# A change to a kernel

A Trainium2 kernel in raw Bass. Each change is traced through the code before it is run; then its result is given, and at the end why.

## The inputs

The reference program's inputs, by name, type and shape:

~~~text
x: float32 [32, 128, 128]
cond_512: float32 [32, 64]
itok_BxS_0_999: int32 [32, 128]
itok_BxS_0_4: int32 [32, 128]
cond_64: float32 [32, 64]
fside_Bx32_0: float32 [32, 32]
mask_BxS_ik0: int32 [32, 128]
L0_cond_k_aff_w: float32 [128, 64]
L0_cond_k_aff_b: float32 [128]
L0_cond_k_w: float32 [128, 128]
L0_cond_k_b: float32 [128]
L0_cond_o_aff_w: float32 [128, 64]
L0_cond_o_aff_b: float32 [128]
L0_cond_o_w: float32 [128, 128]
L0_cond_o_b: float32 [128]
L0_ffn_sim_matrix: float32 [128, 16]
L0_ffn_gates: float32 [16]
L0_ffn_q_proj: float32 [16, 128, 128]
L0_ffn_k_proj: float32 [16, 128, 128]
L0_ffn_v_proj: float32 [16, 128, 128]
L0_ffn_o_proj: float32 [16, 128, 128]
L1_cond_pw_g: float32 [125, 128]
L1_cond_pw_b: float32 [125, 128]
L1_cond_cp_g: float32 [5, 128]
L1_cond_cp_b: float32 [5, 128]
L1_cond_tm_g: float32 [5, 128]
L1_cond_tm_b: float32 [5, 128]
L1_cond_ms_g: float32 [3, 128]
L1_cond_ms_b: float32 [3, 128]
L1_cond_mem_W1: float32 [64, 128]
L1_cond_mem_b1: float32 [128]
L1_cond_mem_W2: float32 [128, 128]
L1_cond_mem_b2: float32 [128]
L1_cond_mem_g: float32 [128]
L1_cond_mem_be: float32 [128]
L1_cond_noi_W1: float32 [64, 128]
L1_cond_noi_b1: float32 [128]
L1_cond_noi_W2: float32 [128, 128]
L1_cond_noi_b2: float32 [128]
L1_cond_noi_g: float32 [128]
L1_cond_noi_be: float32 [128]
L1_cond_res_W1: float32 [32, 128]
L1_cond_res_b1: float32 [128]
L1_cond_res_W2: float32 [128, 128]
L1_cond_res_b2: float32 [128]
L1_cond_res_g: float32 [128]
L1_cond_res_be: float32 [128]
L1_cond_int_W1: float32 [768, 128]
L1_cond_int_b1: float32 [128]
L1_cond_int_W2: float32 [128, 128]
L1_cond_int_b2: float32 [128]
L1_cond_int_g: float32 [128]
L1_cond_int_be: float32 [128]
L1_cond_aw: float32 [6]
L1_ffn_router_w: float32 [8, 128]
L1_ffn_w_gate: float32 [8, 256, 128]
L1_ffn_w_up: float32 [8, 256, 128]
L1_ffn_w_down: float32 [8, 128, 256]
~~~

## The kernel

This version passes the check below. Parts that the changes do not touch are left out, as marked.

~~~python
from contextlib import ExitStack
from itertools import chain
import concourse.bass as bass
from concourse import mybir
F32 = mybir.dt.float32
F32R = mybir.dt.float32r
I32 = mybir.dt.int32
U32 = mybir.dt.uint32
ALU = mybir.AluOpType
ACT = mybir.ActivationFunctionType
AX = mybir.AxisListType.X
P = 128
NBATCH = 32
NTOK = NBATCH * P
TILES = 4
BLK = TILES * P
NBLK = NTOK // BLK
HEADS = 16
HD = P // HEADS
E0 = 16
E1 = 8
HID = 256
GROUP = NBLK // 2
# ... lines 24 to 33 left out
RSQRT_SEED = 0x5F3759DF
NZ0 = NBLK * E0
SECOND_BANK = 5
class Signal:
    def __init__(self, sem, *names):
        self.sem, self.names, self.n = sem, names, 0
        self.place = {name: k for k, name in enumerate(names)}
    def at(self, b, name):
        return self.sem, b * len(self.names) + self.place[name] + 1
    def up(self, b, name):
        self.n += 1
        assert self.at(b, name)[1] == self.n, (name, b, self.n)
        return self.sem, 1
class Once:
    def __init__(self, engine):
        self.engine, self.reached = engine, {}
    def wait_ge(self, sem, value):
        if value > self.reached.get(id(sem), 0):
            self.engine.wait_ge(sem, value)
            self.reached[id(sem)] = value
def view(ap, offset, dims):
    return bass.AP(ap.tensor, ap.offset + offset, [list(ap.ap[0])] + dims)
def bc(ap, n):
    return ap.unsqueeze(2).broadcast_to([P, TILES, n])
def across(ap, n):
    return ap.unsqueeze(1).broadcast_to([P, TILES, n])
def weave(main, *others):
    for _ in main:
        for stage, n in others:
            for _ in range(n):
                next(stage, None)
def finish(*stages):
    while stages:
        stages = [stage for stage in stages if next(stage, False)]
def step(stage, n):
    for _ in range(n):
        next(stage, None)
def col(j):
    return slice(j * P, (j + 1) * P)
def tiles_of(ap):
    return ap.rearrange("p (t f) -> p t f", t=TILES)
def numbered(*stems):
    out = []
    for s in stems:
        out += [s] if isinstance(s, str) else [f"{s[0]}{k}" for k in range(s[1])]
    return out
NORM = ["bn0", "bn1", "bn2", "bn3", "ag0", "ag1", "ag2", "ag3", "eps", "seed",
        "a0", "b0", "y0", "a1", "b1", "y1", "a2", "b2", "y2", "shift"]
OUT_STEPS = [step for j in range(TILES) for step in (f"half{j}", f"whole{j}")]
TERM_STEPS = [step for j in range(TILES) for step in [f"x{j}"] + [f"e{E0 * j + n}" for n in range(E0)]]
XS, KEYS, TURNED, MIRROR, TOP, EXP, VALS, TOTAL, O_TURNED, OUTS, SQUARE, LOGITS = (
    -39, -36, -35, -28, -27, -26, -24, -20, -16, -15, -14, -13)
# ... lines 86 to 97 stand in the diff
def build_program(nc, ins, out):
    with ExitStack() as ctx:
        build(nc, ins, out, ctx)
def build(nc, ins, out, ctx):
    def semaphore(name):
        return ctx.enter_context(nc.semaphore(name))
    def signal(name, *steps):
        return Signal(semaphore(name), *steps)
    def whole(name, shape, dt=F32):
        return ctx.enter_context(nc.sbuf_tensor(name, shape, dt))[:]
    end_word = {"heads": 11712, "projections": 14976, "outputs": 9296, "rings": 6656}
    region = {name: nc.bump_sbuf(4 * words)[0] for name, words in end_word.items()}
    at_word = {}
    def placed(where, layer, name, shape, dt=F32):
        words = 1
        for n in shape[1:]:
            words *= n
        first = at_word.get((where, layer), 0)
        at_word[where, layer] = first + -(-words // 8) * 8
        assert at_word[where, layer] <= end_word[where], (where, name)
        byte = region[where] + 4 * first
        return nc.alloc_sbuf_tensor_at(f"{name}_l{layer}", shape, dt, offset=byte)[:], byte
    def at(where, layer, name, shape, dt=F32):
        return placed(where, layer, name, shape, dt)[0]
    def several(n, where, layer, name, shape, dt=F32):
        return [at(where, layer, f"{name}{k}", shape, dt) for k in range(n)]
    bank = [ctx.enter_context(nc.psum_tensor(f"bank{k}", [P, 512], F32))[:] for k in range(8)]
    banks4 = [tiles_of(b) for b in bank]
    const = whole("const", [P, 272])
    ident, ones, iota = const[:, 0:128], const[:, 128:256], const[:, 256:272]
    sel_raw = whole("sel_raw", [P, E0])
    x1 = whole("x1", [P, NBATCH, P])
    p0 = whole("p0", [P, 298])
    aw = whole("aw", [P, 6])
    p1 = whole("p1", [P, 1833])
    tabs_raw = whole("tabs_raw", [LO + 8, 3, P])
    idval = whole("idval", [LO + 8, 1])
    tok_ids = whole("tok_ids", [P, NBATCH], I32)
    terms = [whole(f"terms{k}", [P, P, E0 // 2 + 1]) for k in range(2)]
    wT = [whole(f"wT{k}", [P, BLK], F32R) for k in range(2)]
    style = whole("style", [P, 2, NBATCH])
    norms = whole("norms", [P, 80])
    H, J, O, R = "heads", "projections", "outputs", "rings"
    z = several(3, R, 0, "z", [P, BLK])
    zh = several(RING, R, 0, "zh", [P, BLK], F32R)
    zl = several(RING, R, 0, "zl", [P, BLK], F32R)
    sel = at(R, 0, "sel", [P, E0, P], F32R)
    wqkv = [at(J, 0, f"wqkv{h}", [P, E0, 3, P], F32R) for h in ("hi", "lo")]
    x0T = several(2, J, 0, "x0T", [P, BLK])
    last_x0T, x0T_last_byte = placed(J, 0, "x0T2", [P, BLK])
    x0T.append(last_x0T)
    lg = tiles_of(bank[7][:, 0:128])[:, :, 0:E0 + 1]
# ... lines 150 to 161 left out
    kT = at(H, 0, "kT", [P, BLK])
    osT = kT
    kk = at(H, 0, "kk", [P, TILES, P + P // 2])
    kd = several(2, H, 0, "kd", [P, TILES, HD, 2 * HEADS])
    prod = at(H, 0, "prod", [P, HEADS, 9, HD])
    dbl = at(H, 0, "dbl", [P, TILES, 2 * HEADS, 7])
    sc = several(2, H, 0, "sc", [P, TILES, HEADS, HEADS])
    mx = at(H, 0, "mx", [P, TILES, HEADS])
    den = several(2, H, 0, "den", [P, TILES, HEADS])
    osum = at(H, 0, "osum", [P, TILES, P])
    av, av_byte = [], []
    for k in range(4):
        ap, byte = placed(H, 0, f"av{k}", [P, QH * HD * HEADS])
# ... lines 175 to 184 left out
    wo = [at(O, 0, f"wo{h}", [P, E0, P], F32R) for h in ("hi", "lo")]
# ... lines 186 to 254 left out
    before = at(H, 1, "before", [P, TILES, E1])
# ... lines 256 to 285 left out
    pw_loaded = [semaphore(f"pw_loaded{k}") for k in range(NBLK)]
    rows_zeroed = [semaphore(f"rows_zeroed{k}") for k in range(2)]
    rows_written = [semaphore(f"rows_written{k}") for k in range(NBLK)]
# ... lines 289 to 300 left out
    keys_act = signal("keys_act", *numbered(("k", 4), "kk0", "kk1", "kd0", "kd1", "dbl0", "dbl1", "mirror", "exp"))
    keys_pe = signal("keys_pe", "keys", "turned")
    prod_dve = signal("prod_dve", "p0", "s0", "p1", "s1", "p2", "s2", "p3", "s3")
# ... lines 304 to 312 left out
    route_dve = signal("route_dve", *numbered(
        "floor0", "floor1", "seed0", "seed1", "a0", "b0", "y0", "z0", "a1", "b1", "y1", "z1", "a2", "b2", "y2", "unit",
        "log", ("top", 4), "top", ("idx", 4), "gate", "none", "less", "pick0", "pick1", "first", "second", "both", "put",
        "mask", "weigh", "sum", "inv", "w", "lo"))
# ... lines 317 to 324 left out
    attn_dve = signal("attn_dve", "max", "scale", "inv", "w_out", "lo")
# ... lines 326 to 329 left out
    cond_dve = signal("cond_dve", *numbered(("w", 6), ("o", 3), ("bn", 3), ("ag", 3), "eps", "seed",
                                            ("n", 9), ("z", 3), "wx0", "wx", "base", ("t", 6), "bias", ("hi", 4),
                                            ("tmp", 4), ("lo", 4), "marks", "filled"))
# ... lines 333 to 361 left out
    def block_at(g, offset, width=1):
        b, k = divmod(g - offset, 16)
        return (b, k) if 0 <= b < NBLK and k < width else (-1, 0)
# ... lines 365 to 399 left out
    def av_terms(b, n):
        j, h0 = QH * n // HEADS, QH * n % HEADS
        return (av[n % 4].rearrange("p (h d s) -> p h d s", h=QH, d=HD),
                view(sc[b % 2][:, j, h0, 0:1], 0, [[HEADS, QH], [0, HD], [1, HEADS]]),
                view(kd[b % 2][:, j, 0, h0:h0 + 1], 0, [[1, QH], [2 * HEADS, HD], [1, HEADS]]))
    def av_on_dve(b, n):
        return b == 0 and n % 4 == 3
    def av_count(b, n):
        pool = sum(not av_on_dve(c, k) for c in range(b + 1) for k in range(16) if (c, k) <= (b, n))
        return pool - 1, 16 * b + n - pool
    def await_av(w, b, n):
        pool, dve = av_count(b, n)
        if av_on_dve(b, n):
            w.wait_ge(*av_made_dve.at(dve, "av"))
        else:
            w.wait_ge(*av_made.at(pool, "av"))
    w_parts = [(0, 3 * P * e, 3 * P) for e in range(E0)] + [(1, 4 * P * k, 4 * P) for k in range(4)]
    def weight_on_dve(c):
        return c % 2 == 0
    def weight_count(c):
        dve = sum(weight_on_dve(k) for k in range(c + 1))
        return c - dve, dve - 1
    def await_weight(w, c):
        pool, dve = weight_count(c)
        if weight_on_dve(c):
            w.wait_ge(*weight_lo_dve.at(dve, "w"))
        else:
            w.wait_ge(*weight_lo.at(pool, "w"))
    def await_weights(w):
        pool, dve = weight_count(len(w_parts) - 1)
        w.wait_ge(*weight_lo.at(pool, "w"))
        w.wait_ge(*weight_lo_dve.at(dve, "w"))
    w_flat = [[h.rearrange("p e i h -> p (e i h)") for h in wqkv], [h.rearrange("p e h -> p (e h)") for h in wo]]
    w_src = [ins["w_qkv"], ins["w_o"]]
    def part1(n):
        return w_raw[:, n, 1, :], wff[:, n, 0, :], wff[:, n, 1, :]
    block = ctx.enter_context(nc.Block())
    @block.tensor
    def _(e):
        w = Once(e)
        def turn(dst, src):
            return e.transpose(dst, src, ident)
        def setup():
            w.wait_ge(loaded["p64"], 16)
            for i in range(2):
                ins_ = e.matmul(bank[6][:, 32 * i:32 * i + 32], p64[:, 128 * i:128 * i + 128], p64[:, 256:288],
                                start=True, stop=True)
            ins_.then_inc(*setup_pe.up(0, "style"))
            w.wait_ge(*setup_dve.at(0, "squares"))
            for i in range(2):
                e.matmul(bank[6][:, 64 + 32 * i:96 + 32 * i], sq_w[:, i, :], sq_style[:, i, :], start=True, stop=True)
            w.wait_ge(loaded["const"], 16)
            e.matmul(bank[6][:, 128:144], ones, sq_sim, start=True, stop=True).then_inc(*setup_pe.up(0, "norm"))
        def keys(b):
# ... lines 454 to 471 stand in the diff
            for j in range(TILES):
                i = turn(bank[7][:, col(j)], osum[:, j, :])
            i.then_inc(*outs_pe.up(b, "turned"))
        def outs(b):
            w.wait_ge(*outs_act.at(b, "s3"))
            e.matmul(bank[7], owT, osT, start=True, stop=True).then_inc(*outs_pe.up(b, "outs"))
        def logits(b):
            x0 = x0T[b % 3]
            w.wait_ge(*outs_act.at(b, "x3"))
            w.wait_ge(*route_act.at(b, "square"))
            w.wait_ge(*setup_dve.at(0, "sn"))
            for j in range(TILES):
                e.matmul(bank[7][:, 32 * j:32 * j + E0], x0[:, col(j)], sn, start=True, stop=True)
                i = e.matmul(bank[7][:, 32 * j + E0:32 * j + E0 + 1], x0sq[:, col(j)], ones[:, 0:1], start=True,
                             stop=True)
            i.then_inc(*route_pe.up(b, "logits"))
        def weights_turned(b):
            w.wait_ge(*route_dve.at(b, "lo"))
            for j in range(TILES):
                i = turn(bank[7][0:LO + E0, col(j)], whl[b % 2][:, j, :])
            i.then_inc(*route_pe.up(b, "turned"))
        def spread(n):
            b, k = divmod(n, E0)
            w.wait_ge(*setup_dve.at(0, "sel"))
            w.wait_ge(*route_act.at(b, "wT"))
            if n >= 1:
                w.wait_ge(*z_made.at(n - 1, "z"))
            e.matmul(bank[3], sel[:, k, :], wT[b % 2], start=True, stop=True).then_inc(
                *spread_made.up(n, "z"))
        def project_hi(n):
            b, k = divmod(n, E0)
            if b == 0:
                await_weight(w, k)
            w.wait_ge(*z_rounded.at(n, "z"))
            for i in range(3):
                if b > 0 and k == 0:
                    w.wait_ge(*attn_act.at(b - 1, f"q{i}"))
                e.matmul(bank[i], wqkv[0][:, k, i, :], zh[n % RING], start=k == 0, stop=False)
                e.matmul(bank[i], wqkv[1][:, k, i, :], zh[n % RING], start=False, stop=False)
        def project_lo(n):
            k = n % E0
            w.wait_ge(*z_split.at(n, "z"))
            for i in range(3):
                ins_ = e.matmul(bank[i], wqkv[0][:, k, i, :], zl[n % RING], start=False, stop=k == E0 - 1)
                if k == E0 - 1 and i < 2:
                    ins_.then_inc(*qk_ready.up(n // E0, ("q", "k")[i]))
            ins_.then_inc(*projected.up(n, "z"))
        def scores(b):
# ... lines 520 to 525 stand in the diff
                w.wait_ge(*feat_act.at(0, "s3"))
            for j in range(TILES):
                i = e.matmul(bank[6][:, col(j)], qT[0][:, col(j)], qT[1][:, col(j)], start=True, stop=True)
            i.then_inc(*attn_pe.up(b, "scores"))
        def p_turned(b):
            w.wait_ge(*attn_act.at(b, "p3"))
            for j in range(TILES):
                i = turn(bank[6][:, col(j)], pexp[:, j, :])
            i.then_inc(*attn_pe.up(b, "p_turned"))
        def v_turned(b):
            w.wait_ge(*attn_act.at(b, "pT"))
            for j in range(TILES):
                i = turn(bank[6][:, col(j)], qT[2][:, col(j)])
            i.then_inc(*attn_pe.up(b, "v_turned"))
        def values(b):
            w.wait_ge(*attn_act.at(b, "vT"))
            for j in range(TILES):
                i = e.matmul(bank[6][:, col(j)], v_tok[:, j, :], pT[:, col(j)], start=True, stop=True)
            i.then_inc(*attn_pe.up(b, "values"))
        def project_out(b, k):
            j, four = k // 4, k % 4
            es = slice(4 * four, 4 * four + 4)
            ob = out_bank(b, k)
            await_weights(w)
            w.wait_ge(*attn_dve.at(b, "lo"))
            n = 16 * b + k - (1 if b > SECOND_BANK or b == SECOND_BANK and k > 0 else 2)
            if n >= 0:
                w.wait_ge(*out_act.at(n // 16, f"e{4 * (n % 16) + 3}"))
            hi, lo = oh[b % 2][:, col(j)], ol[b % 2][:, col(j)]
            e.matmul(ob, hi, wo[0][:, es, :], start=True, stop=False)
            e.matmul(ob, hi, wo[1][:, es, :], start=False, stop=False)
            e.matmul(ob, lo, wo[0][:, es, :], start=False, stop=True).then_inc(*out_pe.up(b, f"g{k}"))
        def cond_first():
            w.wait_ge(*attn_dve.at(NBLK - 4, "lo"))
            w.wait_ge(loaded["pm64"], 16)
            w.wait_ge(loaded["pm32"], 16)
            for i, (wt, s) in enumerate(cond_in):
                ins_ = e.matmul(bank[6][:, 32 * i:32 * i + 32], wt, s, start=True, stop=True)
            ins_.then_inc(*cond_pe.up(0, "first"))
        def cond_second():
            w.wait_ge(*cond_act.at(0, "h2"))
            for i in range(3):
                ins_ = e.matmul(bank[6][0:NBATCH, 128 * i:128 * i + 128], mlp_h[:, i, :], mlp_W2[i], start=True,
                                stop=True)
            ins_.then_inc(*cond_pe.up(0, "second"))
        def cond_turned():
            w.wait_ge(*cond_dve.at(0, "z2"))
            for i in range(3):
                ins_ = e.transpose(bank[6][:, 32 * i:32 * i + 32], mlp_o[:, i, :], ident[0:NBATCH, 0:NBATCH])
            ins_.then_inc(*cond_pe.up(0, "turned"))
        def cond_base():
            w.wait_ge(*cond_act.at(0, "T2"))
            for i in range(3):
# ... lines 579 to 585 left out
        def turned_1(b):
            if b > 1:
                w.wait_ge(*feat_act.at(b - 1, "s3"))
            elif b == 1:
                w.wait_ge(*route_act.at(NBLK - 1, "wT"))
            else:
                w.wait_ge(*attn_dve.at(NBLK - 3, "lo"))
            w.wait_ge(*norm_act.at(b, "n1z3"))
            for j in range(TILES):
                i = turn(feat_bank(b)[:, col(j)], z1[:, j, :])
            i.then_inc(*feat_pe.up(b, "t1"))
        def turned_2(b):
            w.wait_ge(*feat_act.at(b, "f1"))
            w.wait_ge(*out_dve.at(b, "whole3"))
            for j in range(TILES):
                i = turn(feat_bank(b)[:, col(j)], x1[:, TILES * b + j, :])
            i.then_inc(*feat_pe.up(b, "t2"))
        def turned_0(b):
            w.wait_ge(*feat_dve.at(b, "g1"))
            w.wait_ge(*norm_act.at(b, "n2z3"))
            for j in range(TILES):
                i = turn(feat_bank(b)[:, col(j)], z2[:, j, :])
# ... lines 608 to 614 left out
        def mix_begin(b):
            if not own_mix(b):
                w.wait_ge(*feat_dve.at(b, "g0"))
            elif not own_mix(b - 1):
# ... lines 619 to 650 left out
        def second(b):
# ... lines 652 to 658 left out
            for j in range(TILES):
                i = e.matmul(y_bank(b)[:, col(j)], s1T[:, col(j)], W2, start=False, stop=j == TILES - 1)
            i.then_inc(*feat_pe.up(b, "h2"))
        def y_turned(b):
            w.wait_ge(*norm3_act.at(b, "z3"))
            for j in range(TILES):
                i = turn(y_bank(b)[:, col(j)], h2[:, j, :])
            i.then_inc(*y_pe.up(b, "turned"))
        def router(b):
            w.wait_ge(*y_act.at(b, "second"))
            w.wait_ge(*y_act.at(b, "y"))
            for j in range(TILES):
                i = e.matmul(choice_bank(b)[:, E1 * j:E1 * (j + 1)], yT[:, col(j)], routerT, start=True, stop=True)
            i.then_inc(*y_pe.up(b, "router"))
        def rows_turned(b):
            w.wait_ge(*y_act.at(b, "y"))
            for j in range(TILES):
                i = turn(y_bank(b)[:, col(j)], yT[:, col(j)])
# ... lines 677 to 687 left out
        def tile_turned(t):
# ... lines 689 to 692 left out
            turn(bank[0][:, 0:P], xs[t % XS_RING][:, 0:P]).then_inc(*xs_turned.up(t, "t"))
# ... lines 694 to 698 left out
        def tile_gate(t):
# ... lines 700 to 707 left out
            hi, lo = (wff[:, expert_of[t], i, 0:2 * HID] for i in range(2))
            e.matmul(both, xh[t % 2], hi, start=True, stop=False)
            e.matmul(both, xh[t % 2], lo, start=False, stop=False)
# ... lines 711 to 714 left out
        def hidden_turned(t):
# ... lines 716 to 718 left out
            for i in range(2):
                ins_ = turn(bank[6][:, col(i)], hp[t % 2][:, col(i)])
            ins_.then_inc(*h_turned.up(t, "t"))
        def tile_down(t):
            hi, lo = (wff[:, expert_of[t], i, 2 * HID:3 * HID] for i in range(2))
# ... lines 724 to 726 left out
            if t == 0:
                w.wait_ge(*out_act.at(NBLK - 1, "e63"))
            to = bank[4][:, 0:P]
            for i in range(2):
                c = col(i)
                e.matmul(to, hh[t % 2][:, c], hi[:, :, c], start=i == 0, stop=False)
                e.matmul(to, hh[t % 2][:, c], lo[:, :, c], start=False, stop=False)
            w.wait_ge(*h_lo.at(t, "t"))
            for i in range(2):
                c = col(i)
# ... lines 737 to 739 left out
        for g in range(FIRST, END):
            out_block, out_step = block_at(g, PROJ_OUT, 16)
# ... lines 742 to 751 left out
            due(g, SCORES, scores)
            due(g, PT, p_turned)
            due(g, VT, v_turned)
            due(g, PV, values)
# ... lines 756 to 761 left out
            if g == MLP:
                cond_first()
            if g == MLP + 1:
                cond_second()
            if g == MLP + 3:
                cond_turned()
            if g == MLP + 4:
                cond_base()
            if g == MLP + 6:
# ... lines 771 to 789 left out
            cond_due(g, F2, turned_2)
            cond_due(g, TAB, lambda b: table(b, 2))
            cond_due(g, TAB + 1, lambda b: table(b, 1))
            cond_due(g, F0, turned_0)
            cond_due(g, TAB0, lambda b: table(b, 0))
            mix_due(g)
    @block.vector
    def _(e):
        w = Once(e)
        def rsqrt(sig, r, name, x, a, y):
            e.tensor_scalar(y.bitcast(I32), x.bitcast(I32), -0.5, float(RSQRT_SEED), ALU.mult, ALU.add).then_inc(
                *sig.up(r, "seed"))
            w.wait_ge(*sig.at(r, "seed"))
            for k in range(3):
                e.scalar_tensor_tensor(out=a, in0=y, scalar=-0.5, in1=y, op0=ALU.mult, op1=ALU.mult).then_inc(
                    *sig.up(r, f"{name}{3 * k}"))
                w.wait_ge(*sig.at(r, f"{name}{3 * k}"))
                e.tensor_tensor(a, a, x, ALU.mult).then_inc(*sig.up(r, f"{name}{3 * k + 1}"))
                w.wait_ge(*sig.at(r, f"{name}{3 * k + 1}"))
                e.scalar_tensor_tensor(out=x if k == 2 else y, in0=a, scalar=1.5, in1=y, op0=ALU.add,
                                       op1=ALU.mult).then_inc(*sig.up(r, f"{name}{3 * k + 2}"))
                w.wait_ge(*sig.at(r, f"{name}{3 * k + 2}"))
        def setup():
            w.wait_ge(loaded["p0"], 16)
            e.tensor_tensor(sq_w[:, 0, :], kwT, kwT, ALU.mult)
            e.tensor_tensor(sq_w[:, 1, :], owT, owT, ALU.mult)
            e.tensor_tensor(sq_sim, sim, sim, ALU.mult)
            w.wait_ge(*setup_pe.at(0, "style"))
            for i, b in enumerate((k_aff_b, o_aff_b)):
                ins_ = e.tensor_scalar(style[:, i, :], bank[6][:, 32 * i:32 * i + 32], b, None, ALU.add)
            ins_.then_inc(*setup_dve.up(0, "style"))
            w.wait_ge(*setup_dve.at(0, "style"))
            e.tensor_tensor(sq_style, style, style, ALU.mult).then_inc(*setup_dve.up(0, "squares"))
            w.wait_ge(*setup_pe.at(0, "norm"))
            e.tensor_scalar(norms[:, 0:64], bank[6][:, 64:128], 1e-8, None, ALU.add)
            e.tensor_scalar(norms[:, 64:80], bank[6][:, 128:144], 1e-24, None, ALU.max).then_inc(
                *setup_dve.up(0, "added"))
            w.wait_ge(*setup_dve.at(0, "added"))
            rsqrt(setup_dve, 0, "n", norms, *(nrm_tmp[:, i, :] for i in range(2)))
            e.tensor_tensor(sn, sim, norms[:, 64:80], ALU.mult).then_inc(*setup_dve.up(0, "sn"))
            w.wait_ge(*setup_act.at(0, "tanh"))
            e.tensor_scalar(sig_gates[:, 0, :], sig_gates[:, 1, :], 0.5, 0.5, ALU.mult, ALU.add).then_inc(
                *setup_dve.up(0, "sig"))
            e.tensor_reduce(aw_tmp[:, 0, 0:1], aw_rows, AX, ALU.max).then_inc(*setup_dve.up(0, "awmax"))
            w.wait_ge(*setup_dve.at(0, "awmax"))
            e.tensor_scalar(aw_tmp[:, 1, :], aw_rows, aw_tmp[:, 0, 0:1], None, ALU.subtract).then_inc(
                *setup_dve.up(0, "awless"))
            w.wait_ge(*setup_act.at(0, "awexp"))
            e.reciprocal(aw_tmp[:, 3, 1:2], aw_tmp[:, 3, 0:1]).then_inc(*setup_dve.up(0, "awinv"))
            w.wait_ge(*setup_dve.at(0, "awinv"))
            e.tensor_scalar(aw, aw_tmp[:, 2, :], aw_tmp[:, 3, 1:2], None, ALU.mult).then_inc(*setup_dve.up(0, "aw"))
            w.wait_ge(loaded["sel"], 16)
            e.tensor_copy(sel, sel_raw.unsqueeze(2).broadcast_to([P, E0, P])).then_inc(*setup_dve.up(0, "sel"))
        def product(b, j):
            k0 = kk[:, j, 0:P]
            if j == 0:
                w.wait_ge(*keys_act.at(b, "kk1"))
                if b > 0:
# ... lines 848 to 854 stand in the diff
            w.wait_ge(*prod_dve.at(b, f"p{j}"))
            e.tensor_reduce(sc[b % 2][:, j, :, 0:9], prod, AX, ALU.add).then_inc(*prod_dve.up(b, f"s{j}"))
        def top_score(b):
            s = sc[b % 2]
            w.wait_ge(*keys_act.at(b, "mirror"))
            if b > 0:
                w.wait_ge(*keys_dve.at(b - 1, "less"))
            e.tensor_reduce(mx, s, AX, ALU.max).then_inc(*keys_dve.up(b, "top"))
            w.wait_ge(*keys_dve.at(b, "top"))
            e.tensor_tensor(s, s, view(mx, 0, [[HEADS, TILES], [1, HEADS], [0, HEADS]]), ALU.subtract).then_inc(
                *keys_dve.up(b, "less"))
        def total(b):
            w.wait_ge(*keys_act.at(b, "exp"))
            if b > 1:
                w.wait_ge(*vals_dve.at(b - 2, "scaled"))
            e.tensor_reduce(den[b % 2], sc[b % 2], AX, ALU.add).then_inc(
                *total_dve.up(b, "total"))
            w.wait_ge(*total_dve.at(b, "total"))
            e.reciprocal(den[b % 2], den[b % 2]).then_inc(*total_dve.up(b, "inverse"))
        def av_product(b, n):
            dst, p, v = av_terms(b, n)
            k = av_count(b, n)[1]
            w.wait_ge(*keys_act.at(b, "exp"))
            if n >= 4:
                w.wait_ge(*vals_dve.at(b, f"r{n - 4}"))
            e.tensor_tensor(dst, p, v, ALU.mult).then_inc(*av_made_dve.up(k, "av"))
        def weight(c):
            which, first, width = w_parts[c]
            hi, lo = (h[:, first:first + width] for h in w_flat[which])
            w.wait_ge(*weight_hi.at(c, "w"))
            e.tensor_tensor(lo, stage[c % 4][:, 0:width], hi.bitcast(F32), ALU.subtract).then_inc(
                *weight_lo_dve.up(weight_count(c)[1], "w"))
        def add_shifts(b, n):
            j, h0 = QH * n // HEADS, QH * n % HEADS
            await_av(w, b, n)
            if b > 0:
                w.wait_ge(*outs_pe.at(b - 1, "turned"))
            e.tensor_reduce(osum[:, j, HD * h0:HD * (h0 + QH)].rearrange("p (h d) -> p h d", d=HD),
                            av[n % 4].rearrange("p (h d s) -> p h d s", s=HEADS, d=HD), AX, ALU.add).then_inc(
                *vals_dve.up(b, f"r{n}"))
        def scale_values(b):
            on = osum.rearrange("p t (h d) -> p t h d", d=HD)
            w.wait_ge(*vals_dve.at(b, "r15"))
            w.wait_ge(*total_dve.at(b, "inverse"))
            e.tensor_tensor(on, on, den[b % 2].unsqueeze(3).broadcast_to([P, TILES, HEADS, HD]), ALU.mult).then_inc(
                *vals_dve.up(b, "scaled"))
        def inverse_norms(b):
            s = route_dve
            w.wait_ge(*route_pe.at(b, "logits"))
            for k, to in enumerate((sq_p, sq_s)):
                e.tensor_scalar(to, lg[:, :, E0], 1e-24, None, ALU.max).then_inc(*s.up(b, f"floor{k}"))
                yield True
# ... lines 907 to 972 left out
            e.tensor_tensor(ways, ways, second_way, ALU.add).then_inc(*s.up(b, "both"))
# ... lines 974 to 997 left out
        def weights_lo(b):
            w.wait_ge(*route_act.at(b, "hi"))
            wp = whl[b % 2]
            e.tensor_tensor(wp[:, :, LO:LO + E0], w_bank, wp[:, :, 0:E0], ALU.subtract).then_inc(
                *route_dve.up(b, "lo"))
# ... lines 1003 to 1009 left out
        def attention_top(b):
            w.wait_ge(*attn_pe.at(b, "scores"))
            if b > 0:
                w.wait_ge(*attn_dve.at(b - 1, "lo"))
            e.tensor_reduce(sm[:, 0, :], banks4[6], AX, ALU.max).then_inc(*attn_dve.up(b, "max"))
            w.wait_ge(*attn_dve.at(b, "max"))
            e.tensor_scalar(sm[:, 1, :], sm[:, 0, :], -P ** -0.5, None, ALU.mult).then_inc(*attn_dve.up(b, "scale"))
        def attention_weights(b):
            w.wait_ge(*attn_act.at(b, "p3"))
            e.reciprocal(sm[:, 3, :], sm[:, 2, :]).then_inc(*attn_dve.up(b, "inv"))
            w.wait_ge(*attn_dve.at(b, "inv"))
# ... lines 1021 to 1023 left out
            e.tensor_tensor(w_out[b % 2], w_tok[b % 3], bc(sm[:, 3, :], E0), ALU.mult).then_inc(
                *attn_dve.up(b, "w_out"))
        def values_lo(b):
# ... lines 1027 to 1029 left out
            e.tensor_tensor(ol[b % 2], bank[6], oh[b % 2].bitcast(F32), ALU.subtract).then_inc(
                *attn_dve.up(b, "lo"))
# ... lines 1032 to 1047 left out
        def cond_sum():
            w.wait_ge(*keys_pe.at(NBLK - 1, "keys"))
# ... lines 1050 to 1072 left out
        def cond_base():
# ... lines 1074 to 1078 left out
            for k, (src, at_, width) in enumerate(((cp_bT, 0, 5), (tm_bT, 0, 5), (ms_bT, 5, 3))):
                for o in (0, LO):
                    e.tensor_copy(tabT[:, k, o + at_:o + at_ + width], src).then_inc(*s.up(0, f"t{n}"))
# ... lines 1082 to 1085 left out
        def cond_tables():
            s = cond_dve
            w.wait_ge(*s.at(0, "bias"))
            w.wait_ge(*outs_pe.at(NBLK - 1, "outs"))
# ... lines 1090 to 1096 left out
            for k in range(4):
                e.tensor_tensor(tabs[0][LO:LO + 8, k, :], raws[k][LO:LO + 8, :],
                                tabs[1][LO:LO + 8, k, :].bitcast(F32), ALU.subtract).then_inc(*s.up(0, f"lo{k}"))
# ... lines 1100 to 1104 left out
        def split_part(n):
            raw, hi, lo = part1(n)
            w.wait_ge(*ff_hi.at(n, "w"))
            e.tensor_tensor(lo, raw, hi.bitcast(F32), ALU.subtract).then_inc(*ff_lo_dve.up(n // 2, "w"))
# ... lines 1109 to 1142 left out
        def norm_x(b):
            w.wait_ge(*outs_pe.at(NBLK - 1, "outs"))
# ... lines 1145 to 1173 left out
        def choose(b):
# ... lines 1175 to 1195 left out
            e.tensor_tensor(chosen, view(iota, 0, [[0, 2], [0, TILES], [1, E1]]),
# ... lines 1197 to 1205 left out
        def choice_weights(b):
# ... lines 1207 to 1210 left out
            elif b == 1:
                w.wait_ge(*route_act.at(NBLK - 1, "wT"))
# ... lines 1213 to 1216 left out
        def place(b):
# ... lines 1218 to 1221 left out
            elif b > 0:
# ... lines 1223 to 1325 left out
        for g in range(FIRST, END):
# ... lines 1327 to 1331 left out
            due(g, SCORES, attention_top)
            due(g, W_OUT, attention_weights)
            due(g, V_SPLIT, values_lo)
            step(route, 3)
            b, k = block_at(g, PROJ_OUT + 1, 16)
# ... lines 1337 to 1357 left out
            if g == AW:
                cond_weights()
            if g == MLP + 2:
                cond_norm()
            if g == MLP + 3:
                cond_sum()
            if g == MLP + 5:
                cond_base()
            if g == MLP + 7:
                cond_bias()
            if g == TABLES:
# ... lines 1369 to 1372 left out
            weave(tile_due(g, 0, tile_rest), (norm_3, 5), (norm_1, 5), (choice, 6))
            weave(tile_due(g, 0, tile_dest), (norm_3, 2), (norm_1, 2), (choice, 2))
            weave(tile_due(g, 1, hide), (norm_3, 5), (norm_1, 5), (norm_2, 5), (choice, 6), (placing, 2))
            weave(tile_due(g, 2, hidden_rest), (norm_3, 5), (norm_1, 5), (norm_2, 5), (choice, 6), (placing, 2))
            finish(norm_3, norm_2, norm_1, choice, cond_due(g, PLACE + 1, choice_weights), placing)
            finish(cond_due(g, F1, one_hot), cond_due(g, TAB, lambda b: table_scaled(b, 2)),
                   cond_due(g, TAB + 1, lambda b: table_scaled(b, 1)),
                   cond_due(g, TAB0, lambda b: table_scaled(b, 0)))
            for group in range(2):
                if g == COND_AT[GROUP * group + GROUP - 1] + PLACE:
                    finish(map_tiles(group))
            for i in range(GROUP):
                if g == TILES_AT[1] + ADD_A + 4 * i:
                    finish(add_result(i))
                if g == TILES_AT[1] + ADD_B:
                    finish(add_result(GROUP + i))
            n = g - PARTS
            if 0 <= n < E1 and n % 2 == 0:
                finish(split_part(n))
    @block.scalar
    def _(e):
        w = Once(e)
        def setup():
            w.wait_ge(loaded["p0"], 16)
            e.activation(sig_gates[:, 1, :], gates_rows, ACT.Tanh, bias=0.0, scale=0.5).then_inc(
                *setup_act.up(0, "tanh"))
        def setup_exp():
            w.wait_ge(*setup_dve.at(0, "awless"))
            e.activation(aw_tmp[:, 2, :], aw_tmp[:, 1, :], ACT.Exp, bias=0.0, scale=1.0,
                         accum_out=aw_tmp[:, 3, 0:1]).then_inc(*setup_act.up(0, "awexp"))
        def weight(c):
            which, first, width = w_parts[c]
            w.wait_ge(w_loaded[c % 4], 16 * (c // 4 + 1))
            e.activation(w_flat[which][0][:, first:first + width], stage[c % 4][:, 0:width], ACT.Copy).then_inc(
                *weight_hi.up(c, "w"))
        def inputs_scaled(b):
            w.wait_ge(xT_loaded[b % 2], 16 * (b // 2 + 1))
            w.wait_ge(*setup_dve.at(0, "style"))
            if b > 0:
                w.wait_ge(*keys_pe.at(b - 1, "keys"))
            for j in range(TILES):
                c = TILES * b + j
                e.activation(xsT[:, col(j)], xT[b % 2][:, col(j)], ACT.Copy, bias=0.0,
                             scale=style[:, 0, c:c + 1]).then_inc(*in_act.up(b, f"x{j}"))
        def keys_out(b):
            w.wait_ge(*keys_pe.at(b, "keys"))
            w.wait_ge(*setup_dve.at(0, "n8"))
            for j in range(TILES):
                c = TILES * b + j
                e.activation(kT[:, col(j)], bank[7][:, col(j)], ACT.Identity, scale=demod[0][:, c:c + 1],
                             bias=k_b).then_inc(*keys_act.up(b, f"k{j}"))
        def keys_copied(b):
            w.wait_ge(*keys_pe.at(b, "turned"))
# ... lines 1426 to 1432 stand in the diff
                w.wait_ge(*av_made.at(pool, "av"))
# ... lines 1434 to 1440 stand in the diff
            w.wait_ge(*prod_dve.at(b, "s3"))
            if b > 0:
                w.wait_ge(*keys_act.at(b - 1, "mirror"))
            for i in range(2):
                e.activation(dbl[:, :, HEADS * i:HEADS * (i + 1), :], s[:, :, :, 1:8], ACT.Copy).then_inc(
                    *keys_act.up(b, f"dbl{i}"))
            w.wait_ge(*keys_act.at(b, "dbl1"))
            e.activation(s[:, :, :, 9:16], view(dbl, 69, [[7 * 32, TILES], [7, HEADS], [6, 7]]),
                         ACT.Copy).then_inc(*keys_act.up(b, "mirror"))
        def exponents(b):
            w.wait_ge(*keys_dve.at(b, "less"))
            e.activation(sc[b % 2], sc[b % 2], ACT.Exp, bias=0.0, scale=HD ** -0.5).then_inc(*keys_act.up(b, "exp"))
        def outs_scaled(b):
            w.wait_ge(*outs_pe.at(b, "turned"))
            if b > 0:
                w.wait_ge(*outs_pe.at(b - 1, "outs"))
            for j in range(TILES):
                c = TILES * b + j
                e.activation(osT[:, col(j)], bank[7][:, col(j)], ACT.Copy, bias=0.0,
                             scale=style[:, 1, c:c + 1]).then_inc(*outs_act.up(b, f"s{j}"))
        def outs_out(b):
            w.wait_ge(*outs_pe.at(b, "outs"))
            if b > 2:
                w.wait_ge(*z_made.at(E0 * (b - 2) - 1, "z"))
            for j in range(TILES):
                c = TILES * b + j
                e.activation(x0T[b % 3][:, col(j)], bank[7][:, col(j)], ACT.Identity, scale=demod[1][:, c:c + 1],
                             bias=o_b).then_inc(*outs_act.up(b, f"x{j}"))
        def square(b):
            w.wait_ge(*outs_act.at(b, "x3"))
            if b > 0:
                w.wait_ge(*route_pe.at(b - 1, "logits"))
            if b > 2:
                w.wait_ge(*attn_pe.at(b - 3, "values"))
            e.activation(x0sq, x0T[b % 3], ACT.Square).then_inc(*route_act.up(b, "square"))
        def route_exp(b):
            w.wait_ge(*route_dve.at(b, "less"))
            if b > 0:
                w.wait_ge(*route_dve.at(b - 1, "weigh"))
            e.activation(grown, less, ACT.Exp).then_inc(*route_act.up(b, "exp"))
        def weights_hi(b):
            w.wait_ge(*zeroed.at(0, "whl1"))
            w.wait_ge(*route_dve.at(b, "w"))
            if b > 2:
                w.wait_ge(*attn_dve.at(b - 3, "w_out"))
            e.activation(w_tok[b % 3], w_bank, ACT.Copy).then_inc(*route_act.up(b, "tok"))
            if b > 1:
                w.wait_ge(*route_pe.at(b - 2, "turned"))
            e.activation(whl[b % 2][:, :, 0:E0].bitcast(F32R), w_bank, ACT.Copy).then_inc(
                *route_act.up(b, "hi"))
        def weights_copied(b):
            w.wait_ge(*route_pe.at(b, "turned"))
# ... lines 1493 to 1496 left out
            e.activation(wT[b % 2][0:LO + E0, :], bank[7][0:LO + E0, :], ACT.Copy).then_inc(*route_act.up(b, "wT"))
        def round_z(n):
# ... lines 1499 to 1501 left out
            e.activation(zh[n % RING], z[n % 3], ACT.Copy).then_inc(*z_rounded.up(n, "z"))
        def attention_in(b):
# ... lines 1504 to 1507 left out
            for i in range(3):
                w.wait_ge(*(qk_ready.at(b, ("q", "k")[i]) if i < 2 else projected.at(E0 * b + E0 - 1, "z")))
                e.activation(qT[i], bank[i], ACT.Copy).then_inc(*attn_act.up(b, f"q{i}"))
        def soft(b):
            w.wait_ge(*attn_dve.at(b, "scale"))
            if b > 0:
                w.wait_ge(*attn_pe.at(b - 1, "values"))
            for j in range(TILES):
                e.activation(pexp[:, j, :], bank[6][:, col(j)], ACT.Exp, scale=P ** -0.5, bias=sm[:, 1, j:j + 1],
                             accum_out=sm[:, 2, j:j + 1]).then_inc(*attn_act.up(b, f"p{j}"))
        def p_copied(b):
            w.wait_ge(*attn_pe.at(b, "p_turned"))
            w.wait_ge(*route_pe.at(min(b + 2, NBLK - 1), "logits"))
            if b > 0:
                w.wait_ge(*attn_pe.at(b - 1, "values"))
            e.activation(pT, bank[6], ACT.Copy).then_inc(*attn_act.up(b, "pT"))
        def v_copied(b):
            w.wait_ge(*attn_pe.at(b, "v_turned"))
            e.activation(v_tok.rearrange("p t h -> p (t h)"), bank[6], ACT.Copy).then_inc(*attn_act.up(b, "vT"))
        def values_hi(b):
# ... lines 1528 to 1530 left out
            e.activation(oh[b % 2], bank[6], ACT.Copy).then_inc(*attn_act.up(b, "hi"))
        def weigh_out(b, k):
            j, four = k // 4, k % 4
            ob = out_bank(b, k)
            w.wait_ge(*attn_dve.at(b, "w_out"))
# ... lines 1536 to 1538 left out
            if four == 0:
                w.wait_ge(loaded["x1"], 16)
                e.activation(terms[0][:, :, E0 // 2], x1[:, TILES * b + j, :], ACT.Copy).then_inc(
                    *out_act.up(b, f"x{j}"))
            w.wait_ge(*out_pe.at(b, f"g{k}"))
            for i in range(4):
                n = 4 * four + i
                e.activation(terms[four // 2][:, :, n % 8], ob[:, col(i)], ACT.Copy, bias=0.0,
                             scale=w_out[b % 2][:, j, n:n + 1]).then_inc(*out_act.up(b, f"e{4 * k + i}"))
        def cond_hidden():
            w.wait_ge(*cond_pe.at(0, "first"))
            w.wait_ge(loaded["p1"], 16)
            w.wait_ge(*keys_pe.at(NBLK - 1, "keys"))
# ... lines 1552 to 1559 left out
        def weight1(n):
            raw, hi, _ = part1(n)
            w.wait_ge(ff_loaded[n], 16)
            e.activation(hi, raw, ACT.Copy).then_inc(*ff_hi.up(n, "w"))
# ... lines 1564 to 1576 left out
        def normalised_out(b):
# ... lines 1578 to 1580 left out
            for j in range(TILES):
                e.activation(h2[:, j, :], y_bank(b)[:, col(j)], ACT.Identity, scale=rstd[1][:, 2, j:j + 1],
                             bias=rstd[1][:, 3, j:j + 1]).then_inc(*norm3_act.up(b, f"z{j}"))
        def features_1(b):
# ... lines 1585 to 1587 left out
            e.activation(fT[1], feat_bank(b), ACT.Copy).then_inc(*feat_act.up(b, "f1"))
        def features_0(b):
            w.wait_ge(*feat_pe.at(b, "t0"))
            e.activation(fT[0], feat_bank(b), ACT.Copy).then_inc(*feat_act.up(b, "f0"))
        def features_2(b):
            w.wait_ge(*feat_pe.at(b, "t2"))
            e.activation(fT[2], feat_bank(b), ACT.Copy).then_inc(*feat_act.up(b, "f2"))
        def mlp_in(b):
# ... lines 1596 to 1599 left out
            for j in range(TILES):
                c = TILES * b + j
                e.activation(s1T[:, col(j)], mix_bank(b)[:, col(j)], ACT.Silu, bias=base[:, c:c + 1]).then_inc(
# ... lines 1603 to 1614 left out
        def rows_copied(b):
# ... lines 1616 to 1618 left out
            elif b == 1:
                w.wait_ge(*route_act.at(NBLK - 1, "wT"))
            for k, step in enumerate(("first", "second")):
                e.activation(yx[b % 2][:, :, k, 0:P], tiles_of(y_bank(b)), ACT.Copy).then_inc(*y_act.up(b, step))
        def tile_rounded(t):
# ... lines 1624 to 1626 left out
            e.activation(xh[t % 2], bank[0][:, 0:P], ACT.Copy).then_inc(*xs_hi.up(t, "t"))
# ... lines 1628 to 1632 left out
        def hidden_rounded(t):
# ... lines 1634 to 1636 left out
            e.activation(hh[t % 2], bank[6][:, 0:HID], ACT.Copy).then_inc(*h_hi.up(t, "t"))
        def result(t):
# ... lines 1639 to 1641 left out
            e.activation(res[t % RES_RING], bank[4][:, 0:P], ACT.Copy, bias=0.0,
# ... lines 1643 to 1645 left out
        for g in range(FIRST, END):
            due(g, QT, attention_in)
# ... lines 1648 to 1655 left out
            due(g, SOFT, soft)
            due(g, PT, p_copied)
            due(g, VT, v_copied)
            due(g, PV, values_hi)
# ... lines 1660 to 1666 left out
            b, k = block_at(g, PROJ_OUT, 16)
            if b >= 0:
                weigh_out(b, k)
            if g == MLP + 1:
                cond_hidden()
            if g == MLP + 4:
                cond_copied()
            if 0 <= g - PARTS < E1:
                weight1(g - PARTS)
# ... lines 1676 to 1698 left out
    def _(e):
        w = Once(e)
        def weight(c):
            which, first, width = w_parts[c]
            hi, lo = (h[:, first:first + width] for h in w_flat[which])
            w.wait_ge(*weight_hi.at(c, "w"))
            e.tensor_tensor(lo, stage[c % 4][:, 0:width], hi.bitcast(F32), ALU.subtract).then_inc(
                *weight_lo.up(weight_count(c)[0], "w"))
        def av_product(b, n):
            dst, p, v = av_terms(b, n)
            w.wait_ge(*keys_act.at(b, "exp"))
# ... lines 1710 to 1718 left out
        def tables_zeroed():
            w.wait_ge(*keys_pe.at(NBLK - 1, "keys"))
# ... lines 1721 to 1737 left out
        def rows(b):
# ... lines 1739 to 1741 left out
            elif b == 1:
                w.wait_ge(*route_act.at(NBLK - 1, "wT"))
# ... lines 1744 to 1754 left out
        def split_part(n):
            raw, hi, lo = part1(n)
            w.wait_ge(*ff_hi.at(n, "w"))
            e.tensor_tensor(lo, raw, hi.bitcast(F32), ALU.subtract).then_inc(*ff_lo.up(n // 2, "w"))
# ... lines 1759 to 1768 left out
        for g in range(FIRST, END):
# ... lines 1770 to 1778 left out
            if g == MLP:
                tables_zeroed()
            if g == TABLES:
                w.wait_ge(*outs_pe.at(NBLK - 1, "outs"))
# ... lines 1783 to 1794 left out
            if 0 <= g - PARTS < E1 and (g - PARTS) % 2 == 1:
                split_part(g - PARTS)
    @block.sync
    def _(e):
# ... lines 1799 to 1803 left out
        def load_weight(c):
            which, first, width = w_parts[c]
            if c >= 4:
                await_weight(w, c - 4)
            e.dma_start(stage[c % 4][:, 0:width], w_src[which][:, first:first + width]).then_inc(w_loaded[c % 4], 16)
# ... lines 1809 to 1831 left out
        def load_parts(b):
            last = MTILES * (b // GROUP + 1) - 1
            w.wait_ge(*out_dve.at(NBLK - 1, "whole3"))
# ... lines 1835 to 1861 left out
        for b in range(2, NBLK):
# ... lines 1863 to 1867 left out
        w.wait_ge(*keys_pe.at(NBLK - 1, "keys"))
        e.dma_start(pm64, ins["pm64"]).then_inc(loaded["pm64"], 16)
        e.dma_start(pm32, ins["pm32"]).then_inc(loaded["pm32"], 16)
        w.wait_ge(*outs_pe.at(NBLK - 1, "outs"))
# ... lines 1872 to 1874 left out
        for g in range(MLP, END):
            if g == PARTS - 1:
# ... lines 1877 to 1888 left out
        for b in range(GROUP, NBLK):
            load_parts(b)
        for b in range(GROUP, NBLK):
            store(b)
        e.wait_ge(out_written, 16 * NBLK)
def layout(np, v):
# ... lines 1895 to 1930 left out
    token, tile = np.arange(NTOK).reshape(NBLK * TILES, P).T, np.arange(MTILES)
# ... lines 1932 to 1964 left out
~~~

## The check

Each version is built for the chip and then run in the instruction-level simulator with its race detector on. The run must end, and the outputs must be finite and agree with the reference within bounds. A version can fail by a data race, a semaphore race, a deadlock, NaN or inf, wrong values, a read of memory that it has not written, or a refusal by the build. The simulator fills memory that was never written with NaN and refuses most reads of bytes that still belong to an earlier tile.

## Change 1, to the kernel above

~~~diff
--- before.py
+++ after.py
@@ -86,12 +86,12 @@
 UNIT, BEST, MASK, GATE_EXP, WEIGH, W_HI, SPLIT, WT = -12, -11, -10, -9, -8, -7, -6, -5
 PROD = (-34, -32, -31, -30)
 SUM = (-33, -31, -30, -29)
-QT, SCORES, SOFT, PT, W_OUT, VT, PV, V_SPLIT, PROJ_OUT = 16, 17, 18, 19, 20, 20, 21, 22, 23
+QT, SCORES, SOFT, PT, W_OUT, VT, PV, V_SPLIT, PROJ_OUT = 16, 19, 20, 21, 22, 22, 23, 24, 25
 WSPLIT = -38
 STATS1, Z1, PN, F1, F2, STATS2, TAB, Z2, F0, TAB0, MIX, H2, STATS3, Z3, YT, ROWS, COPIES, ROUTER, CHOOSE, RANK, PLACE, SORT = (
     0, 1, 2, 2, 3, 4, 4, 5, 6, 7, 8, 9, 10, 11, 12, 13, 14, 15, 15, 16, 16, 18)
 COND_AT = (102, 110, 118, 126, 136, 144, 152, 160)
-AW, MLP, TABLES, PARTS = 40, 87, 98, 129
+AW, MLP, TABLES, PARTS = 40, 89, 98, 129
 TILES_AT = (150, 189)
 ADD_A, ADD_B = 14, MTILES + 4
 FIRST, END = XS, TILES_AT[1] + MTILES + 8
@@ -454,18 +454,23 @@
             if b > 1:
                 w.wait_ge(*route_act.at(b - 2, "wT"))
             elif b == 1:
-                w.wait_ge(*keys_act.at(0, "kd1"))
+                w.wait_ge(*keys_act.at(0, "k3"))
             w.wait_ge(loaded["p0"], 16)
             w.wait_ge(*in_act.at(b, "x3"))
             e.matmul(bank[7], kwT, xsT, start=True, stop=True).then_inc(*keys_pe.up(b, "keys"))
         def keys_turned(b):
             w.wait_ge(*keys_act.at(b, "k3"))
-            for j in range(TILES):
-                i = turn(bank[7][:, col(j)], kT[:, col(j)])
+            if b > 3:
+                w.wait_ge(*attn_dve.at(b - 4, "lo"))
+            elif b > 0:
+                w.wait_ge(*prod_dve.at(b - 1, "p3"))
+                w.wait_ge(*keys_act.at(b - 1, "kd1"))
+            for j in range(TILES):
+                i = turn(bank[6][:, col(j)], kT[:, col(j)])
             i.then_inc(*keys_pe.up(b, "turned"))
         def values_turned(b):
             if b + 1 < NBLK:
-                w.wait_ge(*keys_act.at(b + 1, "kd1"))
+                w.wait_ge(*keys_act.at(b + 1, "k3"))
             else:
                 w.wait_ge(*route_act.at(b - 1, "wT"))
             w.wait_ge(*vals_dve.at(b, "scaled"))
@@ -520,6 +525,9 @@
             w.wait_ge(*attn_act.at(b, "q2"))
             if b > 0:
                 w.wait_ge(*attn_dve.at(b - 1, "lo"))
+            if b + 3 < NBLK:
+                w.wait_ge(*prod_dve.at(b + 3, "p3"))
+                w.wait_ge(*keys_act.at(b + 3, "kd1"))
             if b == NBLK - 3:
                 w.wait_ge(*cond_dve.at(0, "bias"))
             elif b == NBLK - 2:
@@ -848,7 +856,7 @@
                     w.wait_ge(*prod_dve.at(b - 1, "s3"))
             else:
                 w.wait_ge(*prod_dve.at(b, f"s{j - 1}"))
-            e.tensor_tensor(prod, view(k0, 0, [[HD, HEADS], [0, 9], [1, HD]]),
+            e.tensor_tensor(prod, view(bank[6][:, col(j)], 0, [[HD, HEADS], [0, 9], [1, HD]]),
                             view(k0, 0, [[HD, HEADS], [HD, 9], [1, HD]]), ALU.mult).then_inc(
                 *prod_dve.up(b, f"p{j}"))
         def score_sum(b, j):
@@ -1426,7 +1434,7 @@
             if b > 0:
                 w.wait_ge(*prod_dve.at(b - 1, "p3"))
             for i, width in enumerate((P, P // 2)):
-                e.activation(kk[:, :, i * P:i * P + width], banks4[7][:, :, 0:width], ACT.Copy).then_inc(
+                e.activation(kk[:, :, i * P:i * P + width], banks4[6][:, :, 0:width], ACT.Copy).then_inc(
                     *keys_act.up(b, f"kk{i}"))
             if b > 1:
                 pool, dve = av_count(b - 2, 15)
@@ -1434,7 +1442,7 @@
                 w.wait_ge(*av_made_dve.at(dve - 1, "av"))
             for i in range(2):
                 e.activation(kd[b % 2][:, :, :, HEADS * i:HEADS * (i + 1)],
-                             bank[7].rearrange("p (t h d) -> p t d h", t=TILES, d=HD), ACT.Copy).then_inc(
+                             bank[6].rearrange("p (t h d) -> p t d h", t=TILES, d=HD), ACT.Copy).then_inc(
                     *keys_act.up(b, f"kd{i}"))
         def mirror(b):
             s = sc[b % 2]
~~~

### Trace

1. Hunks in order.
- Schedule: `SCORES`..`PROJ_OUT` move from 17..23 to 19..25, and `MLP` from 87 to 89. `QT`, `TABLES` and `COND_AT` stay.
- PE `keys(1)`: waits on `keys_act` (0,"k3") instead of (0,"kd1").
- PE `keys_turned`: writes `bank[6]` instead of `bank[7]`, with new waits on `attn_dve` (b-4,"lo"), or on `prod_dve` (b-1,"p3") and `keys_act` (b-1,"kd1").
- PE `values_turned`: waits on (b+1,"k3") instead of (b+1,"kd1").
- PE `scores`: new waits on `prod_dve` (b+3,"p3") and `keys_act` (b+3,"kd1").
- DVE `product`: the first input becomes `bank[6][:, col(j)]` instead of `kk`.
- ACT `keys_copied`: the `kk` and `kd` copies read bank 6 instead of bank 7.

2. Schedule in steps. `block_at` puts a stage of block b at g = 16b + offset. Turned keys land at 16b-35, and products are issued at 16b-34, -32, -31 and -30. `scores(b)` sits at 16b+19, and `product(b+3,3)` at 16(b+3)-30 = 16b+18, one step earlier. `values_lo(b-4)` sits at 16(b-4)+24 = 16b-40, before `keys_turned(b)` at 16b-35. The planned use of bank 6 alternates: attention of block b-4, keys of block b, attention of block b-3.

3. Bank 7, after the transposed keys leave it. Does a later PE write hit bank 7 while ACT still reads keys there? The last reader of the keys in bank 7 is now `keys_out`, whose final increment is "k3".
- `keys(1)` waits on (0,"k3"), value 4 of the 12 names per block. Closed.
- `values_turned(0)` waits on (1,"k3") = 16, and `values_turned(6)` on (7,"k3") = 88. `values_turned(7)` keeps its old wait. Closed.
- `keys(b)` for b > 1 still waits on (b-2,"wT").
Bank 7 holds together.

4. Operand legality of the new product. `e.tensor_tensor(prod, view(bank[6]...), view(k0...))` has one PSUM input and one SBUF input, both fp32. The Trainium skill, "PSUM — Partial Sum Buffer", allows VectorE one tensor input from PSUM. The view `[[8,16],[0,9],[1,8]]` reaches element 15·8+7 = 127 of `col(j)`, inside the bank. The values are the same transposed keys that `kk[:, j, 0:P]` copied. Legal, and numerically equal.

5. PE write of bank 6 in `keys_turned` against earlier users.
- b = 0: the earlier content is the setup data. `keys_out` waits on `setup_dve` "n8", which follows "added", the increment on the last DVE read of `bank[6][:, 128:144]`. `keys_turned(0)` waits on (0,"k3"), so the chain orders it.
- b = 1..3: the waits on (b-1,"p3") and (b-1,"kd1") cover the last DVE and ACT readers.
- b = 4..7: the wait is on (b-4,"lo"), the read `e.tensor_tensor(ol[b % 2], bank[6], ...)`. For b = 4 this is (0,"lo"), which follows `scores(0)`, and `scores(0)` waits on (3,"p3") and (3,"kd1"). The readers of block 3's keys are covered through that chain. For b = 7, `scores(3)` waits on block 6 in the same way.
No gap here.

6. `scores(b)` writing bank 6. For b = 0..4 it waits on the readers of block b+3, up to block 7. For b = 5..7 the keys are finished, and (b-1,"lo") carries the order against the attention of block b-1; `scores(6)` also waits on `feat_act` (0,"s3"). `cond_first` at g = 89 waits on (4,"lo"), issued at 64+24 = 88. `scores(5)` at 99 waits on `cond_dve` "bias", issued at `MLP + 7` = 96. The old gap of one step (86 to 87) is kept (88 to 89).

7. Readers of bank 6 against each other. ACT `keys_copied(b)` issues, in order, "kk0", "kk1", "kd0" and "kd1", all now from bank 6. `keys_act` values for b = 0 are kk0 = 5, kk1 = 6, kd0 = 7, kd1 = 8. DVE `product(b, 0)` has `w.wait_ge(*keys_act.at(b, "kk1"))`, plus a wait on its own (b-1,"s3") for b > 0. The function is printed in full between the kernel and the diff, and it contains no wait on "kd1". Before the change that was enough, since the product read only `kk` in SBUF. Now `product(0,0)` may read `bank[6][:, 0:128]` once the semaphore reaches 6, while ACT runs "kd0" and "kd1" over the whole of `bank[6]`, all 128 partitions.

8. Does another wait close it? For b = 0, `product(0,0)` stands at g = -34. The DVE work before it is the setup and `weight(c)`, which waits on `weight_hi` from ACT. If `WSPLIT` = -38 means one part per step, a `weight(c)` ahead of the product could follow an ACT `weight(c)` issued after "kd1". The loop lines that place these calls are left out. The printed DVE waits that lie beyond (b,"kd1") on `keys_act` are "mirror" and "exp" (11 and 12 for b = 0). Those belong to `top_score` and `total` at -27 and -20, after the products of the same block. For block b > 0, those of block b-1 reach only 12b, below kk1 = 12b+6. For b > 1 the `kd` copies also wait on `av_made` of block b-2, which delays them rather than the product. For b = 4..7, attention offsets modulo 16 put `attention_top` and `values_lo` away from 16b-34, and their waits concern earlier ACT work. The printed lines leave `product(b,0)` unordered with "kd0" and "kd1".

9. What such an overlap is. The same skill page states that two engines on one bank and quadrant collide, a ScalarE read with a VectorE read included, whether or not the columns differ. It also warns that readers can get wrong data without an error being raised. The overlap is the expected timing: both engines are released by the completion of "kk1", so the 1152-element product starts alongside the 512-element "kd0" copy. This is a PSUM bank conflict.

10. Deadlock and counts, briefly. No `up` call is added or removed, so the asserts in `Signal.up` keep their order unless shifted stages share a signal, and the attention stages keep their relative order. All new waits point to earlier steps: (b+3,"p3") one step before `scores(b)`, and (b-4,"lo") five steps before `keys_turned(b)`. `p_copied(b)` waits on logits of b+2, issued at 16b+19, before `PT` at 16b+21. `project_out(7)` now ends at 112+25+15 = 152. `tile_down(0)` waits on (7,"e63") near `TILES_AT[0]` = 150 plus an offset. That offset, `out_bank` and the tile stages are left out, so this place stays undecided.

11. Weighing. The bank 7 waits and the PE writes of bank 6 close. The late `project_out` against the tile stages is an unseen possibility, and it would come near g = 150. The unordered ACT and DVE reads of bank 6 stand in printed lines and come first, from g = -34 on. The forecast is a failure by a PSUM bank conflict between `product(b, 0)` and the `kd` copies, reported as a data race.

Verdict before the run: it fails with a data race (chance of passing: 27 in 100).

### Result

The version failed with a data race.

~~~text
PsumBankConflict: PSUM bank conflict (core 0): DVE READ(bank6) and the earlier Activation READ(bank6) both use PSUM bank 6, partitions 0-31, and nothing orders them: the earlier instruction is Activation instruction #17 and engine DVE is only synchronized with Activation instructions through #15.
Prior Instruction I-12386 : ACT Activation out=[dt.float32@kd0_l0_84_set+16:[[1024, 128], [32, 32], [1, 16]]] in=[dt.float32@bank6_set:[[512, 128], [128, 4], [1, 8], [8, 16]], 0, 1, 0] func=ActivationFunctionType.Copy  update:S[keys_act]++1
Current Instruction I-8408 : DVE TensorTensor wait:S[keys_act]>=6 out=[dt.float32@prod_l0_86_set:[[1152, 128], [1, 1152]]] in=[dt.float32@bank6_set:[[512, 128], [8, 16], [0, 9], [1, 8]], dt.float32@kk_l0_83_set:[[768, 128], [8, 16], [1, 72]]] op=AluOpType.mult  update:S[prod_dve]++1
~~~

## Trying a fix

Steps 7 and 8 found this fault: I-8408, `product(0, 0)`, waits for `keys_act>=6`, "kk1", while I-12386, the "kd0" copy (value 7), still reads bank 6. The repair must wait for "kd1", value 8, since both `kd` copies read that bank.

~~~diff
--- before.py
+++ after.py
@@ -852,5 +852,5 @@
             k0 = kk[:, j, 0:P]
             if j == 0:
-                w.wait_ge(*keys_act.at(b, "kk1"))
+                w.wait_ge(*keys_act.at(b, "kd1"))
                 if b > 0:
                     w.wait_ge(*prod_dve.at(b - 1, "s3"))
~~~

With "kd1" counted, all four ACT reads of bank 6 end before the first product, and later products follow it on the same engine. The `kd` copies of block b wait on value products of block b-2, due several steps before 16b-34, so no cycle appears in printed lines. No count changes. The remaining risk is the later attention schedule against left-out tile stages near g = 150 and shared regions; it lowers the chance moderately. Chance of passing: 82 in 100.

The patched version passed the check.

The run confirms that waiting for "kd1" closes the conflict; the patched version was not run on a chip. It cures the fault and gives up the overlap of `product(b, 0)` with both `kd` copies. The cause's 'the "kd0" copy (value 7)' is false: the output starts at +16, so it is the "kd1" copy into tensor `kd0`, value 8. The forecast's "due several steps before 16b-34" rests on left-out loop lines.

## Why change 1 failed

The deciding rule comes from the Trainium skill, "PSUM — Partial Sum Buffer": two engines may not use one bank and quadrant at once, even when both only read. Before the change, waiting for "kk1" sufficed because `product` read only `kk` in SBUF, whose copies were then complete. The `s{j - 1}` waits of products j > 0 are on the DVE's own signal: they put those products behind `product(b, 0)`, and so behind the `kd` copies once `product(b, 0)` waits for "kd1".

A chip would be harmed if the reads overlap (not run): that page reports status 1004 and mostly wrong data for colliding readers.

The trace in hindsight. Steps 7 and 8 decided it, and their conclusion holds. Step 8 names only `top_score` and `total` as the functions that wait beyond "kd1"; `av_product` waits for "exp" too, and "exp" also comes after the products of its block. Step 9 pictured the overlap with "kd0"; the message names the "kd1" copy, a read that step 7 also lists. Step 9 also says that "kk1" releases both engines: only the DVE waits for it, and `keys_copied` has no wait on "kk1" before the `kd` copies. Step 8 had to allow for left-out loop lines and a guess about `WSPLIT`; the message settles that for the first block. Step 10 left the late `project_out(7)` at 152 open on unseen lines. The patched version keeps that schedule and passed, so the check finds no fault there.

To carry over. When a change moves one engine's input from an SBUF copy to a PSUM bank, list every other engine's access to that bank in the same quadrants, reads included. Check that each of them is ordered before the reader or after it; a wait for just the copy it used to need may stop short.
